# A change to a kernel

A Trainium2 kernel in raw Bass. Each change is traced through the code before it is run; then its result is given, and at the end why.

## The inputs

The reference program's inputs, by name, type and shape:

~~~text
x: float32 [8, 512, 512]
ctx_1024: float32 [8, 77, 512]
L0_ffn_w1: float32 [2048, 512]
L0_ffn_b1: float32 [2048]
L0_ffn_w2: float32 [512, 2048]
L0_ffn_b2: float32 [512]
~~~

## The kernel

This version passes the check below.

~~~python
import concourse.bass as bass
from concourse import mybir
from concourse.alu_op_type import AluOpType as ALU
from contextlib import ExitStack
ACT = mybir.ActivationFunctionType
AX = mybir.AxisListType.X
F32 = mybir.dt.float32
BF16 = mybir.dt.bfloat16
P = 128
B, S, D = 8, 512, 512
T = 77
FF = 2048
Q = S // P
K = D // P
NF = FF // P
NT = B * Q
BIG = 1.0e30
EPS_LN = 1.0e-5
EPS_Q = 1.0e-8
MAGIC = 12582912.0
TWO23 = 8388608.0
C = P // B
CW = S // C + 1
SK = T + C - 1
RW = CW + 1
LAST = S - 1 - (C - 1) * CW
PAD = C * CW
DIAG = 40.0
OUT = 128.0
def constants(np):
    p = np.arange(P)
    c = RW - np.arange(RW, dtype=np.float32)
    step = np.eye(P) + np.where((p[:, None] // C == p[None, :] // C) & (p[:, None] == p[None, :] + 1), 1 / OUT, 0)
    first = np.where(p % C == 0, 0, BIG)
    begin = np.where(p % C == C - 1, RW - 1 - LAST, 0)
    return {
        "identity": np.eye(P, dtype=np.float32),
        "walk_step": step.astype(np.float32),
        "codes": np.broadcast_to(np.concatenate([c, c + DIAG]), (P, 2 * RW)).astype(np.float32).copy(),
        "ends": np.stack([first, begin], 1).astype(np.float32),
    }
WB = 8
RECIP_BITS = float(0x7E7311C3)
I32 = mybir.dt.int32
def build(nc, x, ctx_in, w1, b1, w2, b2, identity, walk_step, codes_in, ends_in, out):
    with ExitStack() as stack:
        def sb(name, shape, dt=F32):
            return stack.enter_context(nc.sbuf_tensor(name, shape, dt))
        def sem(name):
            return stack.enter_context(nc.semaphore(name))
        big = sb("big", [P, 4 * NF * S])
        xq_store = sb("xq_store", [P, NF * S])
        w1q_store = sb("w1q_store", [P, 2 * Q * S])
        w2q_store = sb("w2q_store", [P, 2 * Q * S])
        ctx_rows = sb("ctx_rows", [P, B, D])
        ybuf = sb("ybuf", [P, 4, 512])
        ident = sb("ident", [P, P])
        identb = sb("identb", [P, P], BF16)
        walk = sb("walk", [P, P], BF16)
        codes = sb("codes", [P, 2 * RW])
        ends = sb("ends", [P, 2])
        stats = sb("stats", [P, 2, Q, 6])
        mv = sb("mv", [P, 2, Q, 2])
        small = sb("small", [P, 2, 7, Q])
        aa = sb("aa", [P, B])
        tiny = sb("tiny", [P, 1])
        magic = sb("magic", [P, 1])
        walked = sb("walked", [P, SK], BF16)
        wcodes = sb("wcodes", [P, 4, SK], BF16)
        span = sb("span", [P, 2, P], BF16)
        codesb = sb("codesb", [P, RW], BF16)
        rmax = sb("rmax", [P, 2, Q])
        part = sb("part", [P, 8])
        ymax = sb("ymax", [P, NT + 4])
        wsc = sb("wsc", [P, 3, 20])
        bcol = sb("bcol", [P, NF + K])
        aff = sb("aff", [P, 6, NF])
        qrow = sb("qrow", [1, 8])
        qsc = sb("qsc", [P, 2, 2])
        onesr = sb("onesr", [1, P])
        hmax = sb("hmax", [P, B * 4 + 6])
        x2_dram = nc.dram_tensor("x2_dram", (B, P, Q, D), F32, kind="Internal").ap()
        h_dram = nc.dram_tensor("h_dram", (4, P, NF * S), F32, kind="Internal").ap()
        cost_dram = nc.dram_tensor("cost_dram", (B, C * (SK + 1) * CW), F32, kind="Internal").ap()
        s2_dram = nc.dram_tensor("s2_dram", (K, P), F32, kind="Internal").ap()
        b2_dram = nc.dram_tensor("b2_dram", (K, P), F32, kind="Internal").ap()
        half = 2 * NF * S
        X = big[:, 0:half].rearrange("p (b q d) -> p b q d", b=B, q=Q)
        Y2T = big[:, half:2 * half].rearrange("p (b k s) -> p b k s", b=B, k=K)
        H = big[:, :].rearrange("p (n f s) -> p n f s", n=4, f=NF)
        o = half
        R = big[:, o:o + (SK + 2) * RW]
        o += (SK + 2) * RW
        M = big[:, o:o + SK * RW]
        o += SK * RW
        COST = big[:, o:o + SK * CW]
        o += SK * CW
        L = big[:, o:o + SK * RW]
        o += SK * RW
        F = big[:, o:o + SK * RW]
        o += SK * RW
        assert o <= 2 * half
        ctxT = F[:, 0:K * B * T].rearrange("p (k n) -> p k n", k=K)
        dist = [z[:, 0:4 * PAD].rearrange("p (n s) -> p n s", n=4) for z in (R, M)]
        bbw = R[:, 4 * PAD:4 * PAD + 2 * Q * T].rearrange("p (n q i) -> p n q i", n=2, q=Q)
        tail = big[:, 2 * half - 2048:2 * half]
        spans = [tail[0:T, 264 * n:264 * n + 264].bitcast(BF16) for n in range(2)]
        path = [tail[0:T, 528 + 264 * n:792 + 264 * n].bitcast(BF16) for n in range(2)]
        HI, MID, LO = [xq_store[0:T, 2048 * n:2048 * n + 2048].bitcast(BF16).rearrange("p (b d) -> p b d", b=B)
                       for n in range(3)]
        RAW = xq_store[:, :].rearrange("p (n s) -> p n s", n=NF)
        XQ = xq_store[:, :].bitcast(BF16).rearrange("p (b k s) -> p b k s", b=B, k=K)
        HQ = xq_store[:, :].bitcast(BF16).rearrange("p (n f s) -> p n f s", n=2, f=NF)
        Y = w1q_store[:, :].rearrange("p (n q d) -> p n q d", n=2, q=Q)
        YT = w2q_store[:, :].rearrange("p (n k s) -> p n k s", n=2, k=K)
        W1 = w1q_store[:, :].bitcast(BF16).rearrange("p (k f) -> p k f", k=K)
        W2 = w2q_store[:, :].bitcast(BF16).rearrange("p (f d) -> p f d", f=NF)
        XB = w1q_store[:, :].rearrange("p (n q d) -> p n q d", n=2, q=Q)
        s2row = ctx_rows[:, 0, :]
        b2row = ctx_rows[:, 1, :]
        wqb = ybuf[:, :, :].rearrange("p n s -> p (n s)").bitcast(BF16).rearrange("p (n s) -> p n s", n=8)
        bank = [stack.enter_context(nc.psum_tensor(f"bank{n}", [P, 512], F32)) for n in range(8)]
        s_dve = sem("s_dve")
        s_way = sem("s_way")
        s_w2m = sem("s_w2m")
        s_small = sem("s_small")
        s_stat = sem("s_stat")
        s_aa = sem("s_aa")
        s_sq = sem("s_sq")
        s_e = sem("s_e")
        s_const = sem("s_const")
        s_ctx = sem("s_ctx")
        s_x = [sem(f"s_xin{b}") for b in range(B)]
        s_raw = [sem(f"s_raw{n}") for n in range(3)]
        s_zero = sem("s_zero")
        s_gz = sem("s_gz")
        s_gw = [sem(f"s_gw{n}") for n in range(2)]
        s_cost = sem("s_cost")
        s_tiny = sem("s_tiny")
        s_wmax = sem("s_wmax")
        s_ctp = sem("s_ctp")
        s_ctc = sem("s_ctc")
        s_var = sem("s_var")
        s_sd = sem("s_sd")
        s_y = sem("s_y")
        s_ytp = sem("s_ytp")
        s_ytc = sem("s_ytc")
        s_bb = sem("s_bb")
        s_d = sem("s_d")
        s_d2 = sem("s_d2")
        s_s0 = sem("s_s0")
        s_rc = sem("s_rc")
        s_c = sem("s_c")
        s_c_last = sem("s_c_last")
        s_sum_last = sem("s_sum_last")
        s_v = sem("s_v")
        s_wt = sem("s_wt")
        s_wq = sem("s_wq")
        s_wtp = sem("s_wtp")
        s_wtc = sem("s_wtc")
        s_dp = sem("s_dp")
        s_look = sem("s_look")
        s_step = sem("s_step")
        s_dsk = sem("s_dsk")
        s_dskp = sem("s_dskp")
        s_ab = sem("s_ab")
        s_path = sem("s_path")
        s_ex = sem("s_ex")
        s_hi = sem("s_hi")
        s_r1 = sem("s_r1")
        s_mid = sem("s_mid")
        s_lo = sem("s_lo")
        s_x2 = sem("s_x2")
        s_nb = sem("s_nb")
        s_y2 = sem("s_y2")
        s_y2p = sem("s_y2p")
        s_y2c = sem("s_y2c")
        s_spill = sem("s_spill")
        s_mx = sem("s_mx")
        s_mxp = sem("s_mxp")
        s_qr = sem("s_qr")
        s_qb = sem("s_qb")
        s_qs = sem("s_qs")
        s_xt = sem("s_xt")
        s_xg = sem("s_xg")
        s_xq = sem("s_xq")
        s_aff = sem("s_aff")
        s_l1 = sem("s_l1")
        s_h = sem("s_h")
        s_hm = sem("s_hm")
        s_hsp = [sem(f"s_hsp{n}") for n in range(4)]
        s_hre = [sem(f"s_hre{n}") for n in range(4)]
        s_ht = sem("s_ht")
        s_hq = sem("s_hq")
        s_xb = [sem(f"s_xb{n}") for n in range(2)]
        s_xbb = sem("s_xbb")
        s_l2 = sem("s_l2")
        s_o = sem("s_o")
        s_sum = sem("s_sum")
        s_out = [sem(f"s_out{n}") for n in range(2)]
        s_s2w = sem("s_s2w")
        s_s2r = sem("s_s2r")
        s_b1 = sem("s_b1")
        s_rows = sem("s_rows")
        s_b2w = sem("s_b2w")
        s_b2r = sem("s_b2r")
        block = stack.enter_context(nc.Block())
        x_v = x.rearrange("b (q p) d -> b p q d", p=P)
        out_v = out.rearrange("b (q p) d -> b p q d", p=P)
        w1_v = w1.rearrange("(n p) d -> p n d", p=P)
        w2_v = w2.rearrange("(n p) (h f) -> p n h f", p=P, h=4)
        order = [4, 5, 6, 7, 0, 1, 2, 3]
        @block.sync
        def _(sp):
            sp.dma_start(X[:, 0, :, :], x_v[0]).then_inc(s_x[0], 16)
            for dst, src in ((ident[:, :], identity), (ybuf[:, 0, 0:P], walk_step), (codes[:, :], codes_in),
                             (ends[:, :], ends_in)):
                sp.dma_start(dst, src).then_inc(s_const, 16)
            sp.dma_start(ctx_rows[0:T, :, :], ctx_in.rearrange("b i d -> i b d")).then_inc(s_ctx, 16)
            for b in range(1, 3):
                sp.dma_start(X[:, b, :, :], x_v[b]).then_inc(s_x[b], 16)
            for n in range(2):
                sp.dma_start(RAW[:, 8 * n:8 * n + 8, :], w1_v[:, 8 * n:8 * n + 8, :]).then_inc(s_raw[n], 16)
                sp.dma_start(X[:, 3 + n, :, :], x_v[3 + n]).then_inc(s_x[3 + n], 16)
            for b in range(5, B):
                sp.dma_start(X[:, b, :, :], x_v[b]).then_inc(s_x[b], 16)
            with nc.allow_non_contiguous_dma(reason="2048 words, off the critical path"):
                sp.dma_start(bcol[:, 0:NF], b1.rearrange("(n p) -> p n", p=P)).then_inc(s_b1, 16)
                sp.dma_start(bcol[:, NF:NF + K], b2.rearrange("(n p) -> p n", p=P)).then_inc(s_b1, 16)
            sp.wait_ge(s_zero, 1)
            for b in range(B):
                sp.dma_start(cost_dram[b, 0:C * SK * CW].rearrange("(c t) -> c t", c=C),
                             COST[C * b:C * b + C, :]).then_inc(s_gz, 16)
            sp.dma_start(cost_dram[:, C * SK * CW:].rearrange("b (o n) -> (b o) n", o=1),
                         COST[0:B, 0:C * CW]).then_inc(s_gz, 16)
            sp.wait_ge(s_gz, 16 * (B + 1))
            def read_costs(b):
                sp.wait_ge(s_gw[b % 2], 16 * (b // 2 + 1))
                sp.dma_start(COST[C * b:C * b + C, :],
                             cost_dram[b, 0:C * SK * CW].rearrange("(c t) -> c t", c=C)).then_inc(s_cost, 16)
            for b in range(B):
                if b < B - 1:
                    sp.wait_ge(s_c, b + 1)
                else:
                    sp.wait_ge(s_c_last, 1)
                skewed = cost_dram[b].rearrange("(c z) -> c z", c=C)[:, 0:T * CW]
                sp.dma_start(skewed.rearrange("c (i j) -> i c j", j=CW),
                             dist[b % 2][0:T, 3, :].rearrange("i (c j) -> i c j", j=CW)).then_inc(s_gw[b % 2], 16)
                if b >= 1:
                    read_costs(b - 1)
            read_costs(B - 1)
            sp.wait_ge(s_wq, NF)
            sp.dma_start(RAW.rearrange("p (n h) s -> p n h s", n=4), w2_v).then_inc(s_raw[2], 16)
            for b in range(B):
                sp.wait_ge(s_x2, (b + 1) * Q)
                sp.dma_start(x2_dram[b], X[:, b, :, :]).then_inc(s_spill, 16)
            sp.wait_ge(s_s2w, 16)
            sp.wait_ge(s_lo, B)
            sp.dma_start(s2row, s2_dram.rearrange("n (o p) -> o (n p)", o=1).broadcast_to([P, D])).then_inc(s_s2r, 16)
            for n in range(4):
                for g in range(4):
                    sp.wait_ge(s_h, n * NF + 4 * g + 4)
                    sp.dma_start(h_dram[n, :, g * 2048:g * 2048 + 2048],
                                 H[:, n, 4 * g:4 * g + 4, :]).then_inc(s_hsp[n], 16)
            for i in range(B):
                if i == 0:
                    sp.wait_ge(s_spill, 16 * B)
                    sp.wait_ge(s_l1, B * NF)
                if i >= 2:
                    sp.wait_ge(s_out[i % 2], 16 * (i // 2))
                sp.dma_start(XB[:, i % 2, :, :], x2_dram[order[i]]).then_inc(s_xb[i % 2], 16)
                if i == 0:
                    sp.wait_ge(s_rows, 1)
                    with nc.allow_non_contiguous_dma(reason="512 words"):
                        sp.dma_start(b2_dram.rearrange("n p -> p n"), aff[:, 1, 0:K]).then_inc(s_b2w, 16)
                    sp.wait_ge(s_b2w, 16)
                    sp.dma_start(b2row, b2_dram.rearrange("n (o p) -> o (n p)", o=1)
                                 .broadcast_to([P, D])).then_inc(s_b2r, 16)
                if i < 4:
                    for g in range(4):
                        sp.wait_ge(s_hq, 4 * i + g + 4)
                        if g == 0:
                            sp.wait_ge(s_hsp[i], 64)
                        sp.dma_start(H[:, i, 4 * g:4 * g + 4, :],
                                     h_dram[i, :, g * 2048:g * 2048 + 2048]).then_inc(s_hre[i], 16)
                if i >= 1:
                    sp.wait_ge(s_sum, Q * i)
                    sp.dma_start(out_v[order[i - 1]], XB[:, (i - 1) % 2, :, :]).then_inc(s_out[(i - 1) % 2], 16)
            for q in range(Q):
                if q < Q - 1:
                    sp.wait_ge(s_sum, Q * (B - 1) + q + 1)
                else:
                    sp.wait_ge(s_sum_last, 1)
                sp.dma_start(out_v[order[B - 1]][:, q, :], XB[:, (B - 1) % 2, q, :]).then_inc(s_out[(B - 1) % 2], 16)
            sp.wait_ge(s_out[0], 16 * B // 2)
            sp.wait_ge(s_out[1], 16 * (B // 2 - 1 + Q))
        @block.gpsimd
        def _(pool):
            g = nc.gpsimd
            g.memset(COST, 0.0).then_inc(s_zero, 1)
            g.memset(tiny[:, :], 1e-30).then_inc(s_tiny, 1)
            g.memset(onesr[:, :], 1.0).then_inc(s_tiny, 1)
            g.memset(magic[:, :], MAGIC).then_inc(s_tiny, 1)
            for n in range(2):
                g.memset(dist[n][0:T, 3, S:PAD], BIG).then_inc(s_tiny, 1)
            pool.wait_ge(s_const, 64)
            g.tensor_copy(identb[:, :], ident[:, :]).then_inc(s_tiny, 1)
            g.tensor_copy(walk[:, :], ybuf[:, 0, 0:P]).then_inc(s_tiny, 1)
            g.tensor_copy(codesb[:, :], codes[:, 0:RW]).then_inc(s_tiny, 1)
            pool.wait_ge(s_tiny, 8)
            for b in range(B - 1):
                t = dist[b % 2][0:T]
                pool.wait_ge(s_sq, b + 1)
                g.tensor_tensor(t[:, 2, 0:S], t[:, 0, 0:S], t[:, 2, 0:S], ALU.subtract).then_inc(s_v, 1)
                pool.wait_ge(s_v, b + 1)
                pool.wait_ge(s_rc, b + 1)
                g.tensor_tensor(t[:, 2, 0:S], t[:, 2, 0:S], t[:, 3, 0:S], ALU.mult).then_inc(s_e, 1)
                pool.wait_ge(s_e, b + 1)
                g.tensor_tensor(t[:, 3, 0:S], t[:, 1, 0:S], t[:, 2, 0:S], ALU.add).then_inc(s_c, 1)
            for n in range(2 * NF):
                pool.wait_ge(s_wt, n + 1)
                if n >= 8:
                    pool.wait_ge(s_wtp, n - 7)
                g.tensor_scalar(wqb[:, n % 8, :], RAW[:, n % NF, :], -MAGIC, 1.0, ALU.add,
                                ALU.mult).then_inc(s_wq, 1)
                if n in (NF + 3, NF + 7):
                    for b in range(n - NF - 3, n - NF + 1):
                        pool.wait_ge(s_hi, b + 1)
                        g.tensor_tensor(ctx_rows[0:T, b, :], ctx_rows[0:T, b, :], HI[:, b, :],
                                        ALU.subtract).then_inc(s_r1, 1)
                if n in (NF + 11, NF + 15):
                    pool.wait_ge(s_wq, NF + 12)
                    for b in range(n - NF - 11, n - NF - 7):
                        pool.wait_ge(s_mid, b + 1)
                        g.tensor_tensor(LO[:, b, :], ctx_rows[0:T, b, :], MID[:, b, :], ALU.subtract).then_inc(s_lo, 1)
            for b in range(B):
                pool.wait_ge(s_ab, b + 1)
                if b >= 2:
                    pool.wait_ge(s_ex, Q * (b - 1))
                g.tensor_tensor(path[b % 2], spans[0], spans[1], ALU.mult).then_inc(s_path, 1)
            pool.wait_ge(s_qs, 1)
            for b in range(1, B, 2):
                pool.wait_ge(s_y2c, (b + 1) * K)
                for k in range(K):
                    ins = g.tensor_scalar(Y2T[:, b, k, :], Y2T[:, b, k, :], qsc[:, 0, 1:2], MAGIC, ALU.mult, ALU.add)
                ins.then_inc(s_xg, 1)
            pool.wait_ge(s_b2r, 16)
            for i in range(B):
                pool.wait_ge(s_xb[i % 2], 16 * (i // 2 + 1))
                for q in range(Q):
                    g.tensor_tensor(XB[:, i % 2, q, :], XB[:, i % 2, q, :], b2row, ALU.add).then_inc(s_xbb, 1)
                for q in range(Q if i < B - 1 else Q - 1):
                    n = i * Q + q
                    pool.wait_ge(s_xbb, n + 1)
                    pool.wait_ge(s_o, n + 1)
                    g.tensor_tensor(XB[:, i % 2, q, :], XB[:, i % 2, q, :], ybuf[:, q, :], ALU.add).then_inc(s_sum, 1)
        @block.scalar
        def _(act):
            a = nc.scalar
            ID = ACT.Identity
            def root(n, wait):
                act.wait_ge(s_var, wait)
                a.activation(small[:, n % 2, 1, :], small[:, n % 2, 0, :], ACT.Sqrt).then_inc(s_sd, 1)
            def costs(b):
                t = dist[b % 2][0:T]
                act.wait_ge(s_aa, b + 1)
                act.wait_ge(s_d, b + 1)
                if b >= 2:
                    act.wait_ge(s_c, b - 1)
                a.activation(t[:, 0, 0:S], bank[4 + b % 2][0:T, :], ACT.Relu, bias=aa[0:T, b:b + 1],
                             scale=-2.0).then_inc(s_d2, 1)
                act.wait_ge(s_d2, b + 1)
                a.activation(t[:, 1, 0:S], t[:, 0, 0:S], ACT.Sqrt, bias=tiny[0:T, :]).then_inc(s_s0, 1)
                act.wait_ge(s_s0, b + 1)
                a.activation(t[:, 2, 0:S], t[:, 1, 0:S], ACT.Square).then_inc(s_sq, 1)
            root(0, 1)
            for n in range(2 * K):
                act.wait_ge(s_ctp, n + 1)
                k, h = n // 2, n % 2
                a.activation(ctxT[:, k, 4 * T * h:4 * T * h + 4 * T], bank[n % 4][:, 0:4 * T], ID).then_inc(s_ctc, 1)
            act.wait_ge(s_tiny, 8)
            root(1, 2)
            for b in range(B):
                if b >= 2:
                    act.wait_ge(s_d, b - 1)
                for k in range(K):
                    act.wait_ge(s_ytp, b * K + k + 1)
                    a.activation(YT[:, b % 2, k, :], bank[k][:, :], ID).then_inc(s_ytc, 1)
                if b >= 2:
                    act.wait_ge(s_aa, b - 1)
                a.activation(ybuf[0:T, 1 + b % 2, :], ctx_rows[0:T, b, :], ACT.Square,
                             accum_out=aa[0:T, b:b + 1]).then_inc(s_aa, 1)
                if b >= 1:
                    costs(b - 1)
                if b + 2 < B:
                    root(b, b + 3)
            costs(B - 1)
            def weights(n):
                if n >= NF and n % 4 == 0:
                    act.wait_ge(s_wmax, 2 + (n - NF) // 4)
                col = n if n < NF else NF + (n - NF) // 4
                a.activation(RAW[:, n % NF, :], RAW[:, n % NF, :], ID, bias=magic[:, :],
                             scale=wsc[:, 2, col:col + 1]).then_inc(s_wt, 1)
            def turned(m):
                act.wait_ge(s_wtp, m + 1)
                src = bank[m % 4][:, 0:256].bitcast(BF16).rearrange("p (k f) -> p k f", k=4)
                if m < NF:
                    dst = W1[:, :, m * P:m * P + P]
                else:
                    dt_, h = (m - NF) // 4, (m - NF) % 4
                    dst = W2[:, 4 * h:4 * h + 4, dt_ * P:dt_ * P + P]
                a.activation(dst, src, ID).then_inc(s_wtc, 1)
            act.wait_ge(s_wmax, 1)
            for n in range(NF + 2):
                if n < NF:
                    weights(n)
                if n >= 2:
                    turned(n - 2)
            for t in range(5):
                if t < 4:
                    for n in range(NF + 4 * t, NF + 4 * t + 4):
                        weights(n)
                if t == 0:
                    act.wait_ge(s_wq, NF + 4)
                    for b in range(B):
                        a.activation(HI[:, b, :], ctx_rows[0:T, b, :], ID).then_inc(s_hi, 1)
                else:
                    for n in range(NF + 4 * t - 4, NF + 4 * t):
                        turned(n)
                if t == 1:
                    act.wait_ge(s_wq, NF + 8)
                    for b in range(B):
                        act.wait_ge(s_r1, b + 1)
                        a.activation(MID[:, b, :], ctx_rows[0:T, b, :], ID).then_inc(s_mid, 1)
            with nc.allow_non_contiguous_dma(reason="512 words, off the critical path"):
                act.dma_start(s2_dram.rearrange("n p -> p n"), wsc[:, 1, NF:NF + 4]).then_inc(s_s2w, 16)
            def tokens_up(b):
                a.activation(Y2T[:, b, :, :], Y2T[:, b, :, :], ID, bias=magic[:, :],
                             scale=qsc[:, 0, 1:2]).then_inc(s_xt, 1)
            root(0, B + 1)
            for b in range(B):
                act.wait_ge(s_nb, b + 1)
                if b >= 1:
                    act.wait_ge(s_y2p, K * b)
                for q in range(Q):
                    a.activation(ybuf[:, q, :], X[:, b, q, :], ID, bias=small[:, b % 2, 6, q:q + 1],
                                 scale=small[:, b % 2, 5, q:q + 1]).then_inc(s_y2, 1)
                if b + 1 < B:
                    root(b + 1, B + b + 2)
                else:
                    act.wait_ge(s_qs, 1)
                    tokens_up(0)
                for k in range(K):
                    act.wait_ge(s_y2p, b * K + k + 1)
                    a.activation(Y2T[:, b, k, :], bank[k][:, :], ID).then_inc(s_y2c, 1)
            act.wait_ge(s_y2c, B * K)
            tokens_up(2)
            act.wait_ge(s_aff, 1)
            act.wait_ge(s_spill, 16 * B)
            for n in range(B):
                if n == 2:
                    act.wait_ge(s_xq, B)
                for f in range(NF):
                    if n >= 4 and f == 0:
                        act.wait_ge(s_hsp[n - 4], 64)
                    act.wait_ge(s_l1, n * NF + f + 1)
                    if n >= 4 and f % 4 == 0:
                        act.wait_ge(s_hm, (n - 4) * 4 + f // 4 + 1)
                    a.activation(H[:, n % 4, f, :], bank[f % 8][:, :], ACT.Relu, bias=aff[:, 1, f:f + 1],
                                 scale=aff[:, 0, f:f + 1]).then_inc(s_h, 1)
                    if n * NF + f in (7, 15):
                        tokens_up(4 + 2 * (f // 8))
            act.wait_ge(s_qs, 2)
            for i in range(B):
                for g in range(4):
                    if i >= 4:
                        act.wait_ge(s_hre[i - 4], 64)
                    for f, m in [(f, 1) for f in range(4)] if i + g == 0 else [(4 * g, 4)]:
                        a.activation(H[:, i % 4, f:f + m, :], H[:, i % 4, f:f + m, :], ID,
                                     bias=magic[:, :], scale=qsc[:, 1, 1:2]).then_inc(s_ht, 1)
        @block.vector
        def _(dve):
            v = nc.vector
            chain = [0]
            def link(ins):
                chain[0] += 1
                ins.then_inc(s_dve, 1)
                dve.wait_ge(s_dve, chain[0])
            smalls = [0]
            def small_done(ins):
                smalls[0] += 1
                ins.then_inc(s_small, 1)
            def after_small():
                dve.wait_ge(s_small, smalls[0])
            def one_bn(b, q, src, base):
                v.bn_stats(stats[:, b % 2, q, :], src).then_inc(s_stat, 1)
            def rsqrt_step(b, n):
                m = small[:, b % 2]
                after_small()
                if n == 0:
                    small_done(v.reciprocal(m[:, 2, :], m[:, 1, :]))
                elif n == 1:
                    small_done(v.tensor_tensor(m[:, 3, :], m[:, 2, :], m[:, 2, :], ALU.mult))
                elif n == 2:
                    small_done(v.tensor_tensor(m[:, 3, :], m[:, 3, :], m[:, 0, :], ALU.mult))
                elif n == 3:
                    small_done(v.tensor_scalar(m[:, 3, :], m[:, 3, :], -0.5, 1.5, ALU.mult, ALU.add))
                else:
                    small_done(v.tensor_tensor(m[:, 5, :], m[:, 2, :], m[:, 3, :], ALU.mult))
            def variance(b, n):
                dve.wait_ge(s_stat, n)
                for q in range(Q):
                    v.bn_aggr(mv[:, b % 2, q, :], stats[:, b % 2, q, :]).then_inc(s_small, 1)
                smalls[0] += Q
                after_small()
                v.tensor_scalar(small[:, b % 2, 0, :], mv[:, b % 2, :, 1], EPS_LN, None, ALU.add).then_inc(s_var, 1)
            def w1_max(n):
                if n % 8 == 0:
                    dve.wait_ge(s_raw[n // 8], 16)
                v.tensor_reduce(wsc[:, 0, n:n + 1], RAW[:, n, :], AX, ALU.max,
                                apply_absolute_value=True).then_inc(s_dve, 1)
                chain[0] += 1
            def normalized(p):
                m = small[:, p % 2]
                if p >= 2:
                    dve.wait_ge(s_ytp, K * (p - 1))
                for q in range(Q):
                    v.tensor_scalar(Y[:, p % 2, q, :], X[:, p, q, :], mv[:, p % 2, q, 0:1], m[:, 5, q:q + 1],
                                    ALU.subtract, ALU.mult).then_inc(s_y, 1)
                after_small()
                small_done(v.tensor_tensor(m[:, 4, :], m[:, 4, :], mv[:, p % 2, :, 1], ALU.mult))
            def rsqrt_end(p):
                m = small[:, p % 2]
                rsqrt_step(p, 4)
                after_small()
                small_done(v.tensor_tensor(m[:, 4, :], m[:, 5, :], m[:, 5, :], ALU.mult))
            def half_square(p):
                m = small[:, p % 2]
                after_small()
                if p >= 2:
                    dve.wait_ge(s_d, p - 1)
                v.tensor_scalar(bbw[:, p % 2, :, :], m[:, 4, :].unsqueeze(2).broadcast_to([P, Q, T]), -0.5 * D,
                                None, ALU.mult).then_inc(s_bb, 1)
            for b in range(B + 4):
                p = b - 1
                if b < B:
                    dve.wait_ge(s_x[b], 16)
                for q in range(Q):
                    if b < B:
                        v.bn_stats(stats[:, b % 2, q, :], X[:, b, q, :]).then_inc(s_stat, 1)
                    if 1 <= p < B:
                        if q == 0:
                            dve.wait_ge(s_sd, p + 1)
                        rsqrt_step(p, q)
                if 1 <= p < B:
                    rsqrt_end(p)
                if b < B:
                    variance(b, Q * (b + 1))
                if b == 0:
                    dve.wait_ge(s_sd, 1)
                    for q in range(Q):
                        rsqrt_step(0, q)
                    rsqrt_end(0)
                    normalized(0)
                    half_square(0)
                if 1 <= p < B:
                    normalized(p)
                if 3 <= b < 11:
                    w1_max(2 * (b - 3))
                if 1 <= p < B:
                    half_square(p)
                if b - 3 >= 0 and b - 3 < B:
                    n = b - 3
                    t = dist[n % 2][0:T]
                    dve.wait_ge(s_s0, n + 1)
                    if n >= 2:
                        dve.wait_ge(s_gw[n % 2], 16 * (n // 2))
                    v.tensor_scalar(t[:, 3, 0:S].bitcast(I32), t[:, 1, 0:S].bitcast(I32), -1.0, RECIP_BITS, ALU.mult,
                                    ALU.add).then_inc(s_rc, 1)
                if 3 <= b < 11:
                    w1_max(2 * (b - 3) + 1)
                if b - 3 == B - 1:
                    dve.wait_ge(s_sq, B)
                    dve.wait_ge(s_rc, B)
                    link(v.tensor_tensor(t[:, 2, 0:S], t[:, 0, 0:S], t[:, 2, 0:S], ALU.subtract))
                    link(v.tensor_tensor(t[:, 2, 0:S], t[:, 2, 0:S], t[:, 3, 0:S], ALU.mult))
                    v.tensor_tensor(t[:, 3, 0:S], t[:, 1, 0:S], t[:, 2, 0:S], ALU.add).then_inc(s_c_last, 1)
            dve.wait_ge(s_dve, chain[0])
            link(v.tensor_scalar(wsc[:, 1, 0:NF], wsc[:, 0, 0:NF], EPS_Q, 1.0 / 127.0, ALU.max, ALU.mult))
            v.reciprocal(wsc[:, 2, 0:NF], wsc[:, 1, 0:NF]).then_inc(s_wmax, 1)
            def row(t, a, n):
                return R[:, t * RW + a:t * RW + a + n]
            left = [C * (i // C) + (i % C - 1) % C for i in range(32)]
            for n in range(2):
                dve.wait_ge(s_gw[n], 16 * B // 2)
            link(v.memset(R[:, 0:2 * RW], BIG))
            link(v.tensor_copy(R[:, 0:1], ends[:, 0:1]))
            R3 = R.rearrange("p (t j) -> p t j", j=RW)
            L3 = L.rearrange("p (t j) -> p t j", j=RW)
            F3 = F.rearrange("p (t j) -> p t j", j=RW)
            v.memset(L3[:, :, 0:1], 0.0).then_inc(s_dve, 1)
            v.memset(F3[:, :, 0:1], OUT).then_inc(s_dve, 1)
            chain[0] += 2
            v.tensor_tensor(M[:, 0:CW], row(0, 1, CW), row(0, 0, CW), ALU.min).then_inc(s_dp, 1)
            dve.wait_ge(s_cost, 16 * B)
            for t in range(SK):
                dve.wait_ge(s_dp, 1 + 3 * t)
                v.tensor_tensor_scan(row(t + 1, 1, CW), M[:, t * CW:t * CW + CW], COST[:, t * CW:t * CW + CW],
                                     row(t + 1, 0, 1), ALU.min, ALU.add).then_inc(s_dp, 1)
                v.tensor_tensor(F3[:, t, 1:RW], row(t, 0, CW), row(t, 1, CW), ALU.is_le).then_inc(s_dve, 1)
                dve.wait_ge(s_dp, 2 + 3 * t)
                if t + 1 < SK:
                    v.tensor_tensor(M[:, (t + 1) * CW:(t + 2) * CW], row(t + 1, 1, CW), row(t + 1, 0, CW),
                                    ALU.min).then_inc(s_dp, 1)
                    v.stream_shuffle(row(t + 2, 0, 1), row(t + 1, CW, 1), left).then_inc(s_dp, 1)
                v.tensor_tensor(L3[:, t, 1:RW], row(t + 1, 0, CW), M[:, t * CW:t * CW + CW],
                                ALU.is_lt).then_inc(s_dve, 1)
            chain[0] += 2 * SK
            dve.wait_ge(s_dve, chain[0])
            N3 = M.rearrange("p (t j) -> p t j", j=RW)
            def way_on(k, n):
                e = SK - k * WB
                a = max(e - WB, 0)
                if e <= 0:
                    return
                if n == 0:
                    v.scalar_tensor_tensor(out=F3[:, a:e, 1:RW], in0=F3[:, a:e, 1:RW], scalar=DIAG + 1,
                                           in1=codes[:, 1:RW].unsqueeze(1).broadcast_to([P, e - a, CW]),
                                           op0=ALU.mult, op1=ALU.add).then_inc(s_way, 1)
                elif n == 1:
                    dve.wait_ge(s_way, 3 * k + 1)
                    v.scalar_tensor_tensor(out=F3[:, a:e, 1:RW], in0=L3[:, a:e, 1:RW], scalar=0.0,
                                           in1=F3[:, a:e, 1:RW], op0=ALU.is_equal, op1=ALU.mult).then_inc(s_way, 1)
                else:
                    dve.wait_ge(s_way, 3 * k + 2)
                    v.tensor_tensor_scan(M[:, a * RW:e * RW], L[:, a * RW:e * RW], F[:, a * RW:e * RW], OUT,
                                         ALU.mult, ALU.add).then_inc(s_way, 1)
            def w2_max(j):
                n, i = j // 11, j % 11
                if n >= K:
                    return
                col = wsc[:, :, NF + n:NF + n + 1]
                if j == 0:
                    dve.wait_ge(s_raw[2], 16)
                if i < 8:
                    if i == 0 and n:
                        dve.wait_ge(s_w2m, 10 * n)
                    v.tensor_reduce(part[:, i:i + 1], RAW[:, 4 * n + i // 2, 256 * (i % 2):256 * (i % 2) + 256], AX,
                                    ALU.max, apply_absolute_value=True).then_inc(s_w2m, 1)
                elif i == 8:
                    dve.wait_ge(s_w2m, 10 * n + 8)
                    v.tensor_reduce(col[:, 0, :], part[:, :], AX, ALU.max).then_inc(s_w2m, 1)
                elif i == 9:
                    dve.wait_ge(s_w2m, 10 * n + 9)
                    v.tensor_scalar(col[:, 1, :], col[:, 0, :], EPS_Q, 1.0 / 127.0, ALU.max,
                                    ALU.mult).then_inc(s_w2m, 1)
                else:
                    dve.wait_ge(s_w2m, 10 * n + 10)
                    v.reciprocal(col[:, 2, :], col[:, 1, :]).then_inc(s_wmax, 1)
            for n in range(3):
                way_on(0, n)
            both = codes[:, :].rearrange("p (n j) -> p n j", n=2)
            junk = COST[:, 0:2 * RW].rearrange("p (n j) -> p n j", n=2)
            for n in range(SK):
                t = SK - 1 - n
                if n:
                    dve.wait_ge(s_step, n)
                if n % WB == 0:
                    dve.wait_ge(s_way, 3 * (n // WB) + 3)
                at = ends[:, 1:2] if n == 0 else bank[6][:, t:t + 1]
                v.scalar_tensor_tensor(out=junk, in0=both, scalar=at,
                                       in1=N3[:, t, :].unsqueeze(1).broadcast_to([P, 2, RW]), op0=ALU.is_equal,
                                       op1=ALU.mult, accum_out=walked[:, t:t + 1]).then_inc(s_look, 1)
                if n % WB < 3:
                    way_on(n // WB + 1, n % WB)
                else:
                    w2_max((WB - 3) * (n // WB) + n % WB - 3)
            dve.wait_ge(s_look, SK)
            link(v.tensor_copy(wcodes[:, 0, SK - 1:SK], ends[:, 1:2]))
            link(v.tensor_copy(wcodes[:, 0, 0:SK - 1], bank[6][:, 0:SK - 1]))
            link(v.tensor_scalar(wcodes[:, 1, :], wcodes[:, 0, :], DIAG + 0.5, -DIAG, ALU.is_ge, ALU.mult))
            link(v.tensor_tensor(wcodes[:, 2, :], wcodes[:, 0, :], wcodes[:, 1, :], ALU.add))
            link(v.tensor_scalar(wcodes[:, 1, :], walked[:, :], DIAG + 0.5, -DIAG - 1, ALU.is_ge, ALU.mult))
            v.tensor_tensor(wcodes[:, 3, :], walked[:, :], wcodes[:, 1, :], ALU.add).then_inc(s_dsk, 1)
            dve.wait_ge(s_dskp, 1)
            link(v.tensor_copy(span[0:T, :, :], bank[7][0:T, 0:2 * P].rearrange("p (n c) -> p n c", n=2)))
            def on_path(b):
                c3 = codesb[0:T, 1:RW].unsqueeze(1).broadcast_to([T, C, CW])
                sp3 = span[0:T, :, :].rearrange("p n (c b) -> p n b c", b=B)
                if b >= 1:
                    dve.wait_ge(s_path, b)
                for n, op in ((0, ALU.is_ge), (1, ALU.is_le)):
                    ins = v.tensor_tensor(spans[n].rearrange("p (c j) -> p c j", c=C), c3,
                                          sp3[:, n, b, :].unsqueeze(2).broadcast_to([T, C, CW]), op)
                ins.then_inc(s_ab, 1)
            on_path(0)
            on_path(1)
            for b in range(B + 1):
                p = b - 1
                m = small[:, p % 2]
                if b >= 2:
                    dve.wait_ge(s_y2, Q * (b - 1))
                for q in range(Q):
                    n = b * Q + q
                    if b < B:
                        dve.wait_ge(s_ex, n + 1)
                        v.tensor_tensor_reduce(X[:, b, q, :], bank[4 + n % 4][:, :], X[:, b, q, :], 1.0, -3.0e38,
                                               ALU.add, ALU.max, rmax[:, b % 2, q:q + 1]).then_inc(s_x2, 1)
                    if p >= 0:
                        if q == 0:
                            dve.wait_ge(s_sd, B + p + 1)
                        rsqrt_step(p, q)
                for q in range(Q):
                    if b < B:
                        dve.wait_ge(s_x2, b * Q + q + 1)
                        v.bn_stats(stats[:, b % 2, q, :], X[:, b, q, :]).then_inc(s_stat, 1)
                    if p >= 0 and q == 0:
                        rsqrt_step(p, 4)
                    elif p >= 0 and q == 1:
                        after_small()
                        v.scalar_tensor_tensor(out=m[:, 6, :], in0=mv[:, p % 2, :, 0], scalar=-1.0, in1=m[:, 5, :],
                                               op0=ALU.mult, op1=ALU.mult).then_inc(s_nb, 1)
                        small_done(v.tensor_tensor(m[:, 4, :], rmax[:, p % 2, :], mv[:, p % 2, :, 0], ALU.subtract))
                    elif p >= 0 and q == 2:
                        after_small()
                        small_done(v.tensor_tensor(ymax[:, p * Q:p * Q + Q], m[:, 4, :], m[:, 5, :], ALU.mult))
                if b < B:
                    variance(b, Q * (B + b + 1))
                if b + 2 < B:
                    on_path(b + 2)
            after_small()
            def step_size(n, src):
                v.tensor_reduce(ymax[:, NT + n:NT + n + 1], src, AX, ALU.max).then_inc(s_mx, 1)
                dve.wait_ge(s_mxp, n + 1)
                link(v.tensor_reduce(qrow[:, 0:1], bank[7][0:1, 0:P], AX, ALU.max))
                link(v.tensor_scalar(qrow[:, 1:2], qrow[:, 0:1], EPS_Q, 1.0 / 255.0, ALU.max, ALU.mult))
                v.reciprocal(qrow[:, 2:3], qrow[:, 1:2]).then_inc(s_qr, 1)
                dve.wait_ge(s_qb, n + 1)
                v.tensor_copy(qsc[:, n, :], bank[6][:, 0:2]).then_inc(s_qs, 1)
                dve.wait_ge(s_qs, n + 1)
            def on_grid(dst, bias, scale, t, done):
                link(v.reciprocal(t[0], scale))
                link(v.tensor_tensor(t[0], bias, t[0], ALU.mult))
                link(v.scalar_tensor_tensor(out=t[1], in0=t[0], scalar=-1.0, in1=t[0], op0=ALU.mult, op1=ALU.max))
                link(v.tensor_scalar(t[2], t[1], TWO23, TWO23, ALU.add, ALU.subtract))
                link(v.tensor_tensor(t[3], t[1], t[2], ALU.subtract))
                link(v.scalar_tensor_tensor(out=t[3], in0=t[1], scalar=TWO23, in1=t[3], op0=ALU.is_ge, op1=ALU.mult))
                link(v.tensor_tensor(t[2], t[2], t[3], ALU.add))
                link(v.tensor_scalar(t[0], t[0], 0.0, 2.0, ALU.is_ge, ALU.mult))
                link(v.scalar_tensor_tensor(out=t[2], in0=t[0], scalar=-1.0, in1=t[2], op0=ALU.add, op1=ALU.mult))
                v.tensor_tensor(dst, t[2], scale, ALU.mult).then_inc(done, 1)
            step_size(0, ymax[:, 0:NT])
            def tokens_down(b):
                dve.wait_ge(s_xg if b % 2 else s_xt, b // 2 + 1)
                v.tensor_scalar(XQ[:, b, :, :], Y2T[:, b, :, :], MAGIC, 0.0, ALU.subtract, ALU.max).then_inc(s_xq, 1)
            dve.wait_ge(s_wtp, 2 * NF)
            tokens_down(0)
            link(v.tensor_scalar(aff[:, 0, :], wsc[:, 1, 0:NF], qsc[:, 0, 0:1], None, ALU.mult))
            dve.wait_ge(s_b1, 32)
            on_grid(aff[:, 1, :], bcol[:, 0:NF], aff[:, 0, :], [aff[:, 2 + i, :] for i in range(4)], s_aff)
            for b in range(1, B):
                tokens_down(b)
            for n in range(B * 4 - 2):
                dve.wait_ge(s_h, 4 * n + 4)
                tb, g = n // 4, n % 4
                v.tensor_reduce(hmax[:, n:n + 1], H[:, tb % 4, 4 * g:4 * g + 4, :].rearrange("p f s -> p (f s)"), AX,
                                ALU.max).then_inc(s_hm, 1)
            for f in range(NF - 8, NF):
                dve.wait_ge(s_h, (B - 1) * NF + f + 1)
                n = B * 4 - 2 + f - (NF - 8)
                v.tensor_reduce(hmax[:, n:n + 1], H[:, (B - 1) % 4, f, :], AX, ALU.max).then_inc(s_hm, 1)
            dve.wait_ge(s_hm, B * 4 + 6)
            step_size(1, hmax[:, :])
            def hidden(i):
                for g in range(4):
                    if i >= 2 and g == 0:
                        dve.wait_ge(s_l2, Q * (i - 1))
                    for f, m in [(f, 1) for f in range(4)] if i + g == 0 else [(4 * g, 4)]:
                        dve.wait_ge(s_ht, f + 1 if m == 1 else 4 * i + g + 4)
                        v.tensor_scalar(HQ[:, i % 2, f:f + m, :], H[:, i % 4, f:f + m, :], MAGIC, 255.0,
                                        ALU.subtract, ALU.min).then_inc(s_hq, 1)
                    if i + g == 0:
                        link(v.tensor_scalar(aff[:, 0, 0:K], wsc[:, 1, NF:NF + K], qsc[:, 1, 0:1], None, ALU.mult))
                        on_grid(aff[:, 1, 0:K], bcol[:, NF:NF + K], aff[:, 0, 0:K],
                                [aff[:, 2 + i, 0:K] for i in range(4)], s_rows)
            hidden(0)
            dve.wait_ge(s_s2r, 16)
            link(v.tensor_scalar(s2row, s2row, qsc[:, 1, 0:1], None, ALU.mult))
            for i in range(B):
                if i + 1 < B:
                    hidden(i + 1)
                for q in range(Q):
                    n = i * Q + q
                    dve.wait_ge(s_l2, n + 1)
                    if n >= 4:
                        dve.wait_ge(s_sum, n - 3)
                    v.tensor_tensor(ybuf[:, q, :], bank[n % 4][:, :], s2row, ALU.mult).then_inc(s_o, 1)
            dve.wait_ge(s_o, NT)
            dve.wait_ge(s_xbb, NT)
            v.tensor_tensor(XB[:, (B - 1) % 2, Q - 1, :], XB[:, (B - 1) % 2, Q - 1, :], ybuf[:, Q - 1, :],
                            ALU.add).then_inc(s_sum_last, 1)
        @block.tensor
        def _(pe):
            t = nc.tensor
            pe.wait_ge(s_ctx, 16)
            pe.wait_ge(s_const, 64)
            for n in range(2 * K):
                k, h = n // 2, n % 2
                if n >= 4:
                    pe.wait_ge(s_ctc, n - 3)
                for j in range(4):
                    last = t.transpose(bank[n % 4][:, T * j:T * j + T],
                                       ctx_rows[0:T, 4 * h + j, k * P:k * P + P], ident[0:T, 0:T])
                last.then_inc(s_ctp, 1)
            def turn(b):
                for k in range(K):
                    if b == 0 and k == 0:
                        pe.wait_ge(s_ctc, 2 * K)
                    if b >= 1:
                        pe.wait_ge(s_ytc, (b - 1) * K + k + 1)
                    for q in range(Q):
                        if k == 0:
                            pe.wait_ge(s_y, b * Q + q + 1)
                        last = t.transpose(bank[k][:, q * P:q * P + P], Y[:, b % 2, q, k * P:k * P + P], ident[:, :])
                    last.then_inc(s_ytp, 1)
            def distances(b):
                d = bank[4 + b % 2][0:T, :]
                if b >= 2:
                    pe.wait_ge(s_d2, b - 1)
                for k in range(K):
                    if k == K - 1:
                        pe.wait_ge(s_bb, b + 1)
                        for q in range(Q):
                            t.matmul(d[:, q * P:q * P + P], bbw[:, b % 2, q, :], ident[:, :], start=False, stop=False)
                    pe.wait_ge(s_ytc, b * K + k + 1)
                    last = t.matmul(d, ctxT[:, k, b * T:b * T + T], YT[:, b % 2, k, :], start=(k == 0),
                                    stop=(k == K - 1))
                last.then_inc(s_d, 1)
            for b in range(B):
                turn(b)
                distances(b)
            def turn_weights(n, k):
                if k == 0:
                    pe.wait_ge(s_wq, n + 1)
                    if n == 0:
                        pe.wait_ge(s_ytc, B * K)
                    if n >= 4:
                        pe.wait_ge(s_wtc, n - 3)
                ins = t.transpose(bank[n % 4][:, 64 * k:64 * k + 64].bitcast(BF16), wqb[:, n % 8, k * P:k * P + P],
                                  identb[:, :])
                if k == 3:
                    ins.then_inc(s_wtp, 1)
            for n in range(NF):
                for k in range(4):
                    turn_weights(n, k)
            for n in range(SK - 1):
                c = SK - 1 - n
                pe.wait_ge(s_look, n + 1)
                t.matmul(bank[6][:, c - 1:c], walk[:, :], walked[:, c:c + 1], start=True, stop=True).then_inc(s_step, 1)
                if n >= 31:
                    turn_weights(NF + (n - 31) // 4, (n - 31) % 4)
            for j in range(SK - 1 - 31, 4 * NF):
                turn_weights(NF + j // 4, j % 4)
            pe.wait_ge(s_dsk, 1)
            for n in range(2):
                for c in range(C):
                    last = t.matmul(bank[7][0:T, n * P + c * B:n * P + c * B + B], wcodes[:, 2 + n, c:c + T],
                                    identb[:, c:c + C * (B - 1) + 1:C], start=True, stop=True)
            last.then_inc(s_dskp, 1)
            def gather(b):
                pe.wait_ge(s_path, b + 1)
                pe.wait_ge(s_lo, b + 1)
                for q in range(Q):
                    n = b * Q + q
                    if n == 0:
                        pe.wait_ge(s_d2, B)
                    if n >= 4:
                        pe.wait_ge(s_x2, n - 3)
                    for part_, first in ((HI, True), (MID, False), (LO, False)):
                        last = t.matmul(bank[4 + n % 4][:, :], path[b % 2][:, q * P:q * P + P], part_[:, b, :],
                                        start=first, stop=(part_ is LO))
                    last.then_inc(s_ex, 1)
            def turn2(b):
                for k in range(K):
                    if b == 0 and k == 0:
                        pe.wait_ge(s_wtc, 2 * NF)
                    if b >= 1:
                        pe.wait_ge(s_y2c, (b - 1) * K + k + 1)
                    for q in range(Q):
                        if k == 0:
                            pe.wait_ge(s_y2, b * Q + q + 1)
                        last = t.transpose(bank[k][:, q * P:q * P + P], ybuf[:, q, k * P:k * P + P], ident[:, :])
                    last.then_inc(s_y2p, 1)
            def spread(n):
                pe.wait_ge(s_mx, n + 1)
                t.transpose(bank[7][0:1, 0:P], ymax[:, NT + n:NT + n + 1], ident[:, :]).then_inc(s_mxp, 1)
                pe.wait_ge(s_qr, n + 1)
                t.matmul(bank[6][:, 0:2], onesr[:, :], qrow[:, 1:3], start=True, stop=True).then_inc(s_qb, 1)
            gather(0)
            gather(1)
            for b in range(B):
                if b + 2 < B:
                    gather(b + 2)
                elif b == B - 1:
                    pe.wait_ge(s_x2, B * Q)
                    spread(0)
                turn2(b)
            pe.wait_ge(s_qs, 1)
            pe.wait_ge(s_y2c, B * K)
            for b in range(B):
                pe.wait_ge(s_xq, b + 1)
                for f in range(NF):
                    n = b * NF + f
                    if n >= 8:
                        pe.wait_ge(s_h, n - 7)
                    for k in range(K):
                        last = t.matmul(bank[f % 8][:, :], W1[:, k, f * P:f * P + P], XQ[:, b, k, :],
                                        start=(k == 0), stop=(k == K - 1))
                    last.then_inc(s_l1, 1)
            pe.wait_ge(s_h, B * NF)
            spread(1)
            for g in range(4):
                for q in range(Q):
                    for f in range(4 * g, 4 * g + 4):
                        if q == 0:
                            pe.wait_ge(s_hq, f + 1 if g == 0 else g + 4)
                        last = t.matmul(bank[q][:, :], HQ[:, 0, f, q * P:q * P + P], W2[:, f, :],
                                        start=(f == 0), stop=(f == NF - 1))
                    if g == 3:
                        last.then_inc(s_l2, 1)
            for i in range(1, B):
                for q in range(Q):
                    n = i * Q + q
                    pe.wait_ge(s_o, n - 3)
                    for f in range(NF):
                        if q == 0 and f % 4 == 0:
                            pe.wait_ge(s_hq, 4 * i + f // 4 + 4)
                        last = t.matmul(bank[n % 4][:, :], HQ[:, i % 2, f, q * P:q * P + P], W2[:, f, :],
                                        start=(f == 0), stop=(f == NF - 1))
                    last.then_inc(s_l2, 1)
_INS = ["x", "ctx_1024", "L0_ffn_w1", "L0_ffn_b1", "L0_ffn_w2", "L0_ffn_b2"]
def kernel(**inputs):
    import numpy as np
    import concourse.bacc as bacc
    from concourse.bass_utils import run_bass_kernel_spmd as run
    nc = bacc.Bacc("TRN2", target_bir_lowering=False, num_devices=1, dynamic_dma_scratch_size=1024)
    arrays, args = {}, []
    for name in _INS:
        arrays[f"in_{name}"] = np.ascontiguousarray(inputs[name])
    for name, a in constants(np).items():
        arrays[f"const_{name}"] = a
    for name, a in arrays.items():
        args.append(nc.dram_tensor(name, a.shape, mybir.dt.from_np(a.dtype), kind="ExternalInput").ap())
    out = nc.dram_tensor("out_0", (B, S, D), F32, kind="ExternalOutput").ap()
    build(nc, *args, out)
    r = run(nc, [arrays], core_ids=[0])
    return r.results[0]["out_0"]
~~~

## The check

Each version is built for the chip and then run in the instruction-level simulator with its race detector on. The run must end, and the outputs must be finite and agree with the reference within bounds. A version can fail by a data race, a semaphore race, a deadlock, NaN or inf, wrong values, a read of memory that it has not written, or a refusal by the build. The simulator fills memory that was never written with NaN and refuses most reads of bytes that still belong to an earlier tile. The race detector takes semaphore waits and drains, with what follows from them, as order. Queue order serves between TensorE's matmuls and transposes, except in the row-tile case below; on another engine it does not order a compute instruction's write after an earlier compute instruction's read, whatever the distance. It also counts as data races, when nothing orders them, two engines on one PSUM bank and 32-partition quadrant, reads included; two matmuls from different row tiles of one tiling mode into one bank and quadrant; and two Pool instructions in which different Q7 cores both read or both write the same 16 partitions, the cores being counted from each operand's start partition. A wait on an engine's compute instruction covers its earlier compute instructions. Most reads of SBUF or PSUM bytes last written under another tensor's name are refused, padding included.

## Change 1, to the kernel above

~~~diff
--- before.py
+++ after.py
@@ -917,8 +917,14 @@
                         last = t.matmul(bank[f % 8][:, :], W1[:, k, f * P:f * P + P], XQ[:, b, k, :],
                                         start=(k == 0), stop=(k == K - 1))
                     last.then_inc(s_l1, 1)
+            def keep_awake(n):
+                for _ in range(n):
+                    t.matmul(bank[0][:, :], W1[:, 0, 0:P], XQ[:, 0, 0, :], start=True, stop=True)
+            pe.wait_ge(s_h, B * NF - 7)
+            keep_awake(9)
             pe.wait_ge(s_h, B * NF)
             spread(1)
+            keep_awake(5)
             for g in range(4):
                 for q in range(Q):
                     for f in range(4 * g, 4 * g + 4):
~~~

### Trace

1. The single hunk, in the TensorE block. It adds `keep_awake(n)`, which issues n matmuls into `bank[0][:, :]` with stationary `W1[:, 0, 0:P]` and moving `XQ[:, 0, 0, :]`, start and stop both True. It adds `pe.wait_ge(s_h, B * NF - 7)`, then nine such matmuls before the old wait and `spread(1)`, and five more after `spread(1)`. It touches bank 0, `w1q_store`, `xq_store` and `s_h`; no semaphore is incremented.

2. Operand legality. `W1[:, 0, 0:P]` is [128, 128] bf16 and `XQ[:, 0, 0, :]` is [128, 512] bf16, the same forms as layer 1 uses. The output is 512 fp32, exactly one bank. The build has nothing here to refuse.

3. Is bank 0 free at the first wait? Layer 1 writes `bank[f % 8]`, so bank 0 serves f = 0 and f = 8. For b = 7, f = 8 the number is n = 7*16 + 8 = 120, and ScalarE's read of it raises `s_h` to 121. The wait value is 128 - 7 = 121, so that last read of bank 0 has finished. ScalarE may still read banks 1 to 7 for n = 121..127, which are other banks. The count is exact.

4. Does bank 0 clash later? `spread(1)` writes banks 7 and 6 after `s_h` reaches 128, and VectorE reads those, not bank 0. Layer 2 writes `bank[0]` for q = 0 with `start=(f == 0)`, on the same queue and in the same full-array tile, so the leftover product is overwritten. VectorE first reads bank 0 after `s_l2` reaches 1, an increment on a matmul behind all the new ones. PSUM is clean.

5. Who else uses the bytes of `W1[:, 0, 0:P]`? `W1` is `w1q_store` as bf16 with row length 8192, so these are bytes 0 to 255 of each partition. `XB` views the same store as fp32 (n=2, q=4, d=512), and `XB[:, 0, :, :]` covers bytes 0 to 8191. The new read therefore lies inside XB slot 0.

6. When is XB slot 0 loaded? The sync queue at i = 0 runs `sp.wait_ge(s_spill, 16 * B)`, `sp.wait_ge(s_l1, B * NF)`, then `sp.dma_start(XB[:, i % 2, :, :], x2_dram[order[i]])`. `s_l1` reaches 128 on the last layer 1 matmul, n = 127. That was the last reader of W1 before the change. All fourteen new matmuls come behind n = 127 in TensorE order, so a wait on its increment covers none of them.

7. Could another wait on the sync queue hold the DMA back? Before i = 0 it waits for `s_h` up to 3*16 + 12 + 4 = 64, and `s_spill` is 128 from the eight X spills. `s_s2w` and `s_lo` are met far earlier. For i = 0 the `i >= 2` wait is skipped, and `s_rows` comes only after the load. Nothing in this chain depends on a keep_awake matmul. In the other direction TensorE waits only on `s_h` and, inside `spread(1)`, on `s_mx` and `s_qr`; none of those follows the load either. The DMA write of partition bytes 0 to 255 and the matmul reads are unordered both ways.

8. Do the times meet? The matmul of n = 127 itself needs `s_h` of 120, and the new wait needs 121, so the first nine start about when the DMA is issued. The last five come after the VectorE reductions and the broadcast, by which time the load may well have landed. The reads would then take fp32 halves as bf16 weights, harmless to the output since bank 0 is overwritten, yet still a race.

9. The moving operand. `XQ[:, 0, 0, :]` shares bytes 0 to 1023 of `xq_store` with `HQ[:, 0, 0, :]`. VectorE's `hidden(0)` writes that after `s_ht` of 1, which follows `s_qs` of 2, which follows `s_qb` of 2, raised by the matmul in `spread(1)`. The first nine matmuls are in front of that matmul and so are covered. The five after it are not: `hidden(0)` may write f = 0 while they read. TensorE has no wait between `spread(1)` and `keep_awake(5)`. This is a second unordered pair.

10. Deadlock: `s_h` of 121 is reached because ScalarE needs only `s_l1` of 121 and the earlier `s_hm`, both independent of the new code. No cycle appears.

11. Weighing. The bank and semaphore counts are right, but the stale W1 read against the XB load is unordered on every schedule, and the late XQ read against the HQ write adds another. Results would likely stay numerically right, so the forecast is that the race detector reports the first of these as a data race on SBUF.

Verdict before the run: it fails with a data race (chance of passing: 3 in 100).

### Result

The version failed with a data race.

~~~text
RaceCondition: Single-core race (core 0)
WRITE(w1q_store) without proper synchronization with prior op READ(w1q_store) which is PE instruction #1222, but this WRITE is only synchronized with PE instructions through #1213. The current op is SDMA packets on HWDGE queue of SP (qSPDynamicHW) engines 0,1,2,3,4,5,6,7,8,9,10,11,12,13,14,15 (#68 on engine 0).
Prior Instruction I-5094 :  PE Matmult out=[dt.float32@bank0_set:[[512, 128], [1, 512]]] in=[dt.bfloat16@xq_store_set:[[16384, 128], [1, 512]], dt.bfloat16@w1q_store_set:[[8192, 128], [1, 128]]] start_tensor_calc=True stop_tensor_calc=True tile_size=(128, 128) tile_position=(0, 0) 
Current Instruction I-167 :  SP DMACopy wait:S[s_l1]>=128 out=[dt.float32@w1q_store_set:[[4096, 128], [1, 2048]]] in=[dt.float32@x2_dram_set+1048576:[[2048, 128], [1, 2048]]] queue=qSPDynamicHW mode=Copy oob_is_err=True cce_op=AluOpType.bypass single_packet=False ant_dge_precooked=True  update:S[s_xb0]+=16
~~~

## Trying a fix

Steps 5 to 8 found it: the `s_xb0` load waits for `s_l1` at 128, covering PE #1213, while #1222 lies nine later. The added matmul needs operands that stay unwritten through layer 2; `W2` supplies both, which also removes step 9's `XQ` read.

~~~diff
--- before.py
+++ after.py
@@ -920,5 +920,5 @@
             def keep_awake(n):
                 for _ in range(n):
-                    t.matmul(bank[0][:, :], W1[:, 0, 0:P], XQ[:, 0, 0, :], start=True, stop=True)
+                    t.matmul(bank[0][:, :], W2[:, 0, 0:P], W2[:, 0, :], start=True, stop=True)
             pe.wait_ge(s_h, B * NF - 7)
             keep_awake(9)
~~~

`w2q_store` has no writer after `turned`, and TensorE already waits in `turn2(0)` for `s_wtc` at 2 * NF, so all fourteen reads find finished weights. The stores shared with `XB` and `HQ` are no longer read. Operand shapes and bank 0 are unchanged, and layer 2 restarts bank 0 with `start=True`. The remaining risk is a PSUM or semaphore fault hidden by this one; the 121 count for bank 0 argues against it. Chance of passing: 95 in 100.

The patched version passed the check.

The run confirms that reading `W2` cures the fault; the patched version was not run on a chip. All fourteen matmuls, both counts of `keep_awake` and the wait at `B * NF - 7` remain, and no wait is added, so the `XB` load can still overlap them. The pass shows no further race for the other operand either, although no run tested the two operand changes apart. No other printed place needs mending.

## Why change 1 failed

By the check's rule, a wait on an engine's compute instruction covers that instruction and its earlier compute instructions, not later ones. Before the change the last layer 1 matmul was the last reader of `W1`, so the load's wait was enough.

On a chip the reads could be torn, but the product goes only to bank 0, which layer 2 overwrites; the Trainium skill's PSUM page says that a first matmul overwrites. The output is unharmed.

The trace in hindsight. The forecast was right, by the right cause; steps 5 and 6 decided it. Step 10 is false in "ScalarE needs only `s_l1` of 121 and the earlier `s_hm`": its queue also passes `act.wait_ge(s_hsp[n - 4], 64)` at n = 7, f = 0. The sync queue's spills meet that wait without the new matmuls, so the conclusion stands. The failing run bears out the first pair. Step 9's second pair follows from the code, but the message does not name it; the patched version removes it together with the first, so no run shows it alone.

To carry over. When dummy matmuls are added behind the last use of an operand, check every later writer of those bytes, under any view of the store, for a wait, its own or one reached through a chain of waits, on an increment of a compute instruction or an explicit drain of TensorE that the new reads precede; a throwaway output does not exempt the reads.
